# A change to a kernel

A Trainium2 kernel in Tile for eight cores. Each change is traced through the code before it is run; then its result is given, and at the end why.

## The inputs

From the reference program:

~~~python
kernel_name = 'mk_prb_d1_jaxref_r4_57c1df'
_drawn_inputs = setup_float32
def setup_float32(seed: int=0):
    np.random.seed(seed)
    _w = jnp.asarray
    def _L0_attn_setup():
        import jax, jax.numpy as jnp
        import numpy as np
        HEADS = 16
        DIM_HEAD = 64
        B, T, C = (4, 512, 256)
        def apply_rope(x):
            d = x.shape[-1]
            seq_len = x.shape[1]
            inv_freq = 1.0 / 10000.0 ** (jnp.arange(0, d, 2, dtype=jnp.float32) / d)
            pos = jnp.arange(seq_len, dtype=jnp.float32)
            ang = pos[:, None] * inv_freq[None, :]
            sin = jnp.sin(ang)[None]
            cos = jnp.cos(ang)[None]
            x1, x2 = (x[..., 0::2], x[..., 1::2])
            rot = jnp.stack([x1 * cos - x2 * sin, x1 * sin + x2 * cos], axis=-1)
            return rot.reshape(x.shape)
        key = jax.random.key(0)
        ks = jax.random.split(key, 6)
        inner = HEADS * DIM_HEAD
        w = 0.02
        return {'x': jax.random.normal(ks[0], (B, T, C), dtype=jnp.float32), 'Wq': jax.random.normal(ks[1], (C, inner), dtype=jnp.float32) * w, 'Wk': jax.random.normal(ks[2], (C, inner), dtype=jnp.float32) * w, 'Wv': jax.random.normal(ks[3], (C, inner), dtype=jnp.float32) * w, 'Wo': jax.random.normal(ks[4], (inner, C), dtype=jnp.float32) * w, 'bo': jnp.zeros((C,), dtype=jnp.float32)}
    _L0_attn_in = _L0_attn_setup()
    def _L0_ffn_setup():
        import jax, jax.numpy as jnp
        import numpy as np
        B, S, D, E, H, K = (64, 512, 256, 32, 1024, 8)
        key = jax.random.key(0)
        k0, k1, k2, k3 = jax.random.split(key, 4)
        x = jax.random.normal(k0, (B, S, D), jnp.float32)
        gate_w = jax.random.normal(k1, (E, D), jnp.float32) * (1.0 / np.sqrt(D))
        gate_b = jnp.zeros((E,), jnp.float32)
        w1 = jax.random.normal(k2, (E, D + 1, H), jnp.float32) * (1.0 / np.sqrt(D + 1))
        w2 = jax.random.normal(k3, (E, H + 1, D), jnp.float32) * (1.0 / np.sqrt(H + 1))
        return {'x': x, 'gate_w': gate_w, 'gate_b': gate_b, 'w1': w1, 'w2': w2}
    _L0_ffn_in = _L0_ffn_setup()
    _d = {'L0_attn_x': _L0_attn_in['x'], 'L0_attn_Wq': _L0_attn_in['Wq'], 'L0_attn_Wk': _L0_attn_in['Wk'], 'L0_attn_Wv': _L0_attn_in['Wv'], 'L0_attn_Wo': _L0_attn_in['Wo'], 'L0_attn_bo': _L0_attn_in['bo'], 'L0_ffn_gate_w': _L0_ffn_in['gate_w'], 'L0_ffn_gate_b': _L0_ffn_in['gate_b'], 'L0_ffn_w1': _L0_ffn_in['w1'], 'L0_ffn_w2': _L0_ffn_in['w2']}
    _x0 = _d['L0_attn_x']
    _d['L0_attn_x'] = jax.random.normal(jax.random.fold_in(jax.random.key(0), 1), (4, 1024, 256), dtype=_x0.dtype)
    del _x0
    return _d
def setup_float32(seed=0):
    import zlib
    import numpy as np
    out = dict(_drawn_inputs(seed))
    spreads = {'L0_attn_bo': (0.0, 0.1), 'L0_ffn_gate_b': (0.0, 0.1)}
    factors = {'L0_attn_Wq': 8.0, 'L0_attn_Wk': 8.0, 'L0_attn_Wv': 3.311, 'L0_attn_Wo': 3.303}
    for name, (base, spread) in spreads.items():
        noise = np.random.default_rng([zlib.crc32(name.encode()), seed]).standard_normal(out[name].shape)
        drawn = base * np.exp(spread * noise) if base else spread * noise
        out[name] = jnp.asarray(drawn.astype(out[name].dtype))
    for name, factor in factors.items():
        out[name] = (out[name] * factor).astype(out[name].dtype)
    return out
def setup_inputs():
    return {k: jnp.asarray(v).astype(jnp.bfloat16) for k, v in setup_float32(0).items()}
~~~

## The kernel

This version passes the check below.

~~~python
import numpy as np
import concourse.bass as bass
import concourse.tile as tile
from concourse import mybir
BF = mybir.dt.bfloat16
F32 = mybir.dt.float32
ALU = mybir.AluOpType
ACTF = mybir.ActivationFunctionType
def input_shard_spec():
    return {
        "L0_attn_x": (("core_a", "core_b"), None, None),
        "L0_attn_Wq": (None, "hbm"),
        "L0_attn_Wk": (None, "hbm"),
        "L0_attn_Wv": (None, "hbm"),
        "L0_attn_Wo": ("hbm", None),
        "L0_ffn_gate_w": ("hbm", None),
        "L0_ffn_gate_b": ("hbm",),
        "L0_ffn_w1": (("hbm", "core_a", "core_b"), None, None),
        "L0_ffn_w2": (("hbm", "core_a", "core_b"), None, None),
    }
def _bf16(a):
    import ml_dtypes
    return np.ascontiguousarray(a.astype(ml_dtypes.bfloat16))
def _tables():
    d = np.arange(128) % 64
    inv = 1.0 / 10000.0 ** ((2.0 * (d // 2)) / 64.0)
    ang = inv.astype(np.float32)[:, None] * np.arange(1024, dtype=np.float32)[None, :]
    sign = np.where(d % 2 == 0, -1.0, 1.0)[:, None]
    return _bf16(np.stack([np.cos(ang), np.sin(ang) * sign], axis=1))
def kernel(tc, ins, outs):
    nc = tc.nc
    x_d = ins["L0_attn_x"]
    out_d = outs[0]
    T, C, HD = 1024, 256, 512
    NT = 8
    tab_d = nc.inline_tensor(_tables(), name="ropetab")
    id_d = nc.inline_tensor(_bf16(np.eye(128)), name="identm")
    from contextlib import ExitStack
    es = ExitStack()
    with es:
        cpool = es.enter_context(tc.tile_pool(name="const", bufs=1))
        wpool = es.enter_context(tc.tile_pool(name="work", bufs=2))
        ptpool = es.enter_context(tc.tile_pool(name="pt", bufs=3))
        ps2 = es.enter_context(tc.tile_pool(name="ps2", bufs=3, space=bass.MemoryType.PSUM))
        ps1 = es.enter_context(tc.tile_pool(name="ps1", bufs=2, space=bass.MemoryType.PSUM))
        def S2(dt=F32):
            return ps2.tile([128, 2, 512], F32, tag="s", name="s")
        def S1():
            return ps1.tile([128, 512], F32, tag="m", name="m")
        def S1b():
            return ps1.tile([128, 1024], BF, tag="m", name="mb")
        SP = mybir.EngineType.SP
        es.enter_context(tc.manual_schedule(engines={SP}))
        x_sb = cpool.tile([128, NT, C], BF, name="x_sb")
        x_v = x_d[:, :, :].rearrange("o (t p) c -> p (o t) c", p=128)
        ident = cpool.tile([128, 128], BF, name="ident")
        wq = cpool.tile([128, 2, HD], BF, name="wq")
        wk = cpool.tile([128, 2, HD], BF, name="wk")
        wv = cpool.tile([128, 2, HD], BF, name="wv")
        tab = cpool.tile([128, 2, T], BF, name="tab")
        gw = cpool.tile([16, C], BF, name="gw")
        gb = cpool.tile([16, 1], BF, name="gb")
        bo_b = cpool.tile([128, C], BF, name="bo_b")
        wo = cpool.tile([128, 4, C], BF, name="wo")
        w1 = cpool.tile([128, 4, 2, 1024], BF, name="w1")
        w1b = cpool.tile([4, 1024], BF, name="w1b")
        w2 = cpool.tile([128, 4, 8, C], BF, name="w2")
        w2b = cpool.tile([4, C], BF, name="w2b")
        def ldw(w, n):
            return dict(out=w[:], in_=ins["L0_attn_" + n][:, :].rearrange("(c p) n -> p c n", p=128))
        nc.sync.dma_start(out=x_sb[:, 0:2, :], in_=x_v[:, 0:2, :])
        nc.scalar.dma_start(out=ident[:], in_=id_d[:, :])
        nc.scalar.dma_start(**ldw(wq, "Wq"))
        nc.sync.dma_start(out=x_sb[:, 2:4, :], in_=x_v[:, 2:4, :])
        nc.sync.dma_start(**ldw(wk, "Wk"))
        nc.scalar.dma_start(out=tab[:], in_=tab_d[:, :, :])
        nc.sync.dma_start(**ldw(wv, "Wv"))
        nc.sync.dma_start(out=x_sb[:, 4:8, :], in_=x_v[:, 4:8, :])
        def load_late(g):
            if g == 0:
                nc.sync.dma_start(out=gw[:], in_=ins["L0_ffn_gate_w"][:, :])
                nc.sync.dma_start(out=gb[:], in_=ins["L0_ffn_gate_b"][:].unsqueeze(1))
                nc.sync.dma_start(out=bo_b[:], in_=ins["L0_attn_bo"][:].partition_broadcast(128))
                nc.sync.dma_start(out=w1b[:], in_=ins["L0_ffn_w1"][:, 256, :])
                nc.sync.dma_start(out=w2b[:], in_=ins["L0_ffn_w2"][:, 1024, :])
            if g == 1:
                nc.sync.dma_start(out=wo[:], in_=ins["L0_attn_Wo"][:, :].rearrange("(k p) n -> p k n", p=128))
            for e in (2 * (g % 2), 2 * (g % 2) + 1):
                if g < 2:
                    nc.sync.dma_start(out=w1[:, e], in_=ins["L0_ffn_w1"][e, 0:256, :].rearrange("(c p) h -> p c h", p=128))
                else:
                    nc.sync.dma_start(out=w2[:, e], in_=ins["L0_ffn_w2"][e, 0:1024, :].rearrange("(k p) o -> p k o", p=128))
        oneh = ident[0:4, 0:4].unsqueeze(2).to_broadcast([4, 4, 4])
        stats = cpool.tile([128, NT, 6], F32, name="stats")
        mv = cpool.tile([128, NT, 2], F32, name="mv")
        rstd = cpool.tile([128, NT], F32, name="rstd")
        nmr = cpool.tile([128, NT], F32, name="nmr")
        veps = cpool.tile([128, NT], F32, name="veps")
        mhalf = cpool.tile([128, 2], F32, name="mhalf")
        nc.gpsimd.memset(mhalf[:], -0.5)
        xn = cpool.tile([128, NT, C], BF, name="xn")
        xnT = cpool.tile([128, 2, T], BF, name="xnT")
        xb = cpool.tile([128, NT, C], F32, name="xb")
        qk = cpool.tile([128, 2, 4, T], BF, name="qk")
        v_sb = cpool.tile([128, NT, 8, 65], BF, name="v_sb")
        nc.gpsimd.memset(v_sb[:, :, :, 64:65], 1.0)
        def prep(k):
            sl = slice(2 * k, 2 * k + 2)
            tk = slice(256 * k, 256 * k + 256)
            for t in (2 * k, 2 * k + 1):
                nc.vector.bn_stats(out=stats[:, t, :], in_=x_sb[:, t, :])
            for t in (2 * k, 2 * k + 1):
                nc.vector.bn_aggr(out=mv[:, t, :], in_=stats[:, t, :])
            nc.vector.tensor_scalar(out=veps[:, sl], in0=mv[:, sl, 1], scalar1=1e-5, scalar2=None, op0=ALU.add)
            nc.gpsimd.tensor_tensor(out=rstd[:, sl], in0=veps[:, sl], in1=mhalf[:], op=ALU.pow)
            nc.vector.scalar_tensor_tensor(out=nmr[:, sl], in0=mv[:, sl, 0], scalar=-1.0, in1=rstd[:, sl], op0=ALU.mult, op1=ALU.mult)
            for t in (2 * k, 2 * k + 1):
                nc.vector.tensor_scalar(out=xn[:, t, :], in0=x_sb[:, t, :], scalar1=rstd[:, t:t + 1], scalar2=nmr[:, t:t + 1], op0=ALU.mult, op1=ALU.add)
            tp = S1b()
            for c in range(2):
                for i2 in range(2):
                    o = (c * 2 + i2) * 128
                    nc.tensor.transpose(out=tp[:, o:o + 128], in_=xn[:, 2 * k + i2, c * 128:(c + 1) * 128], identity=ident[:])
            nc.vector.tensor_copy(out=xnT[:, :, tk], in_=tp[:, 0:512].rearrange("p (c t) -> p c t", c=2))
            for qi, w in enumerate((wq, wk)):
                ps = S2()
                pv = ps[:].rearrange("p a (b t) -> p (a b) t", b=2)
                for p in range(4):
                    for c in range(2):
                        nc.tensor.matmul(pv[:, p, :], w[:, c, p * 128:(p + 1) * 128], xnT[:, c, tk], start=(c == 0), stop=(c == 1))
                xt = wpool.tile([128, 4, 256], BF, tag="xt", name="xt")
                nc.scalar.copy(out=xt[:], in_=pv)
                xr = wpool.tile([128, 4, 256], BF, tag="xr", name="xr")
                nc.sync.dma_start(out=xr[0::2], in_=xt[1::2])
                nc.sync.dma_start(out=xr[1::2], in_=xt[0::2])
                t1 = wpool.tile([128, 4, 256], BF, tag="t1", name="t1")
                nc.vector.tensor_tensor(out=t1[:], in0=xt[:], in1=tab[:, 0, tk].unsqueeze(1).to_broadcast([128, 4, 256]), op=ALU.mult)
                t2 = wpool.tile([128, 4, 256], BF, tag="t2", name="t2")
                nc.vector.tensor_tensor(out=t2[:], in0=xr[:], in1=tab[:, 1, tk].unsqueeze(1).to_broadcast([128, 4, 256]), op=ALU.mult)
                nc.vector.tensor_tensor(out=qk[:, qi, :, tk], in0=t1[:], in1=t2[:], op=ALU.add)
            ps = S2()
            for i2 in range(2):
                t = 2 * k + i2
                for c in range(2):
                    nc.tensor.matmul(ps[:, i2, :], xnT[:, c, t * 128:(t + 1) * 128], wv[:, c, :], start=(c == 0), stop=(c == 1))
            nc.scalar.copy(out=v_sb[:, sl, :, 0:64], in_=ps[:].rearrange("p i (h d) -> p i h d", h=8))
        def prep_res(k):
            for t in (2 * k, 2 * k + 1):
                nc.gpsimd.tensor_tensor(out=xb[:, t, :], in0=x_sb[:, t, :], in1=bo_b[:], op=ALU.add)
        o_sb = cpool.tile([128, NT, HD], BF, name="o_sb")
        rec = cpool.tile([128, 4, 4, 4], F32, name="rec")
        def scores(k, p):
            pt = ptpool.tile([128, 2, 1920], BF, tag="pt", name="pt")
            for u in range(k + 1):
                ps = S2()
                for jj in range(2):
                    j = 2 * u + jj
                    q0 = 256 * k + (128 if j == 2 * k + 1 else 0)
                    N = 256 * (k + 1) - q0
                    for h in range(2):
                        r = slice(64 * h, 64 * h + 64)
                        nc.tensor.matmul(ps[:, h, jj * 256:jj * 256 + N], qk[r, 1, p, j * 128:(j + 1) * 128], qk[r, 0, p, q0:q0 + N], start=True, stop=True)
                W = 512 if u < k else 384
                nc.scalar.activation(out=pt[:, :, 512 * u:512 * u + W], in_=ps[:, :, 0:W], func=ACTF.Exp, scale=0.125)
            b = 512 * k
            for h in range(2):
                dv = pt[:, h, b:b + 512].rearrange("p (j x) -> p j x", j=2)[:, :, 0:128] if k < 3 else None
                if dv is None:
                    for jj in range(2):
                        nc.gpsimd.affine_select(out=pt[:, h, b + 256 * jj:b + 256 * jj + 128], in_=pt[:, h, b + 256 * jj:b + 256 * jj + 128], pattern=[[1, 128]], compare_op=ALU.is_ge, fill=0.0, base=0, channel_multiplier=-1)
                else:
                    nc.gpsimd.affine_select(out=dv, in_=dv, pattern=[[0, 2], [1, 128]], compare_op=ALU.is_ge, fill=0.0, base=0, channel_multiplier=-1)
            return pt
        def av(k, p, pt):
            ps = S1()
            pv = ps[:, 0:260].rearrange("p (n d) -> p n d", n=4)
            for i2 in range(2):
                i = 2 * k + i2
                for h in range(2):
                    for j in range(i + 1):
                        o = j * 256 + (128 if (i2 == 1 and j <= 2 * k) else 0)
                        nc.tensor.matmul(pv[:, i2 * 2 + h, :], pt[:, h, o:o + 128], v_sb[:, j, 2 * p + h, :], start=(j == 0), stop=(j == i))
            nc.vector.reciprocal(out=rec[:, p, k, :].unsqueeze(2), in_=pv[:, :, 64:65])
            nc.vector.tensor_tensor(
                out=o_sb[:, 2 * k:2 * k + 2, 128 * p:128 * p + 128].rearrange("p i (h d) -> p i h d", h=2),
                in0=pv[:, :, 0:64].rearrange("p (i h) d -> p i h d", i=2),
                in1=rec[:, p, k, :].rearrange("p (i h) -> p i h", i=2).unsqueeze(3).to_broadcast([128, 2, 2, 64]),
                op=ALU.mult)
        mT = cpool.tile([128, T], BF, name="mT")
        oT = cpool.tile([128, C], BF, name="oT")
        nc.gpsimd.memset(mT[:], 0.0)
        nc.gpsimd.memset(oT[:], 0.0)
        m_tok = cpool.tile([128, NT, 16], BF, name="m_tok")
        snd1 = cpool.tile([128, 8, 8], BF, name="snd1")
        rcv1 = cpool.tile([128, 8, 8], BF, name="rcv1")
        snd2 = cpool.tile([128, 8, 8], BF, name="snd2")
        rcv2 = cpool.tile([128, 8, 8], BF, name="rcv2")
        def routing():
            gwT = cpool.tile([128, 2, 16], BF, name="gwT")
            tp = S1b()
            for c in range(2):
                nc.tensor.transpose(out=tp[:, c * 16:(c + 1) * 16], in_=gw[:, c * 128:(c + 1) * 128], identity=ident[0:16, 0:16])
            nc.vector.tensor_copy(out=gwT[:].rearrange("p c e -> p (c e)"), in_=tp[:, 0:32])
            gbf = cpool.tile([16, 1], F32, name="gbf")
            nc.vector.tensor_copy(out=gbf[:], in_=gb[:])
            rt = cpool.tile([16, 3, T], F32, name="rt")
            lg, ex, rp, sel = rt[:, 0, :], rt[:, 1, :], rt[:, 2, :], rt[:, 2, :]
            ps = S2()
            for n in range(2):
                for c in range(2):
                    nc.tensor.matmul(ps[0:16, n, :], gwT[:, c, :], xnT[:, c, n * 512:(n + 1) * 512], start=(c == 0), stop=(c == 1))
            nc.scalar.activation(out=lg.rearrange("p (a b) -> p a b", a=2), in_=ps[0:16, :, :], func=ACTF.Identity, bias=gbf[:])
            mx = cpool.tile([16, 8], F32, name="mx")
            nc.vector.max(out=mx[:], in_=lg)
            nmx = cpool.tile([16, 1], F32, name="nmx")
            nc.vector.tensor_scalar(out=nmx[:], in0=mx[:, 0:1], scalar1=-1.0, scalar2=None, op0=ALU.mult)
            sm = cpool.tile([16, 1], F32, name="sm")
            nc.scalar.activation(out=ex, in_=lg, func=ACTF.Exp, bias=nmx[:], accum_out=sm[:])
            nc.vector.match_replace(out=rp, in_to_replace=mx[:], in_values=lg, imm_value=-3.0e38)
            nc.vector.tensor_tensor(out=sel, in0=lg, in1=rp, op=ALU.not_equal)
            rs = cpool.tile([16, 1], F32, name="rs")
            nc.vector.reciprocal(out=rs[:], in_=sm[:])
            nc.vector.scalar_tensor_tensor(out=mT[0:16, :], in0=ex, scalar=rs[:], in1=sel, op0=ALU.mult, op1=ALU.mult)
            ps = S1()
            for t in range(NT):
                nc.tensor.matmul(ps[:, t * 16:(t + 1) * 16], mT[:, t * 128:(t + 1) * 128], ident[:, 0:16], start=True, stop=True)
            nc.vector.tensor_copy(out=m_tok[:].rearrange("p t e -> p (t e)"), in_=ps[:, 0:128])
            ps = S1()
            for c in range(2):
                for t in range(NT):
                    nc.tensor.matmul(ps[:, c * 16:(c + 1) * 16], xn[:, t, c * 128:(c + 1) * 128], m_tok[:, t, :], start=(t == 0), stop=(t == NT - 1))
            for hh in range(2):
                nc.vector.tensor_copy(
                    out=snd1[:].rearrange("p (b s) (c e) -> p b s c e", s=2, c=2)[:, :, hh],
                    in_=ps[:, 0:32].rearrange("p (c b e) -> p b c e", c=2, b=4))
        def ffn(hh_v, cc, sem2):
            mt = cpool.tile([128, 2, 4, 4], BF, name="mt")
            nc.vector.tensor_copy(
                out=mt[:].rearrange("p c e b -> p b c e").unsqueeze(2),
                in_=rcv1[:].rearrange("p (b s) (c e) -> p b s c e", s=2, c=2)[:, :, bass.ds(hh_v, 1)])
            ps = S1()
            for k in range(8):
                nc.tensor.matmul(ps[:, k * 16:(k + 1) * 16], w1b[:, k * 128:(k + 1) * 128], oneh, start=True, stop=False, skip_group_check=True)
            for e in range(4):
                for k in range(8):
                    o = (k * 4 + e) * 4
                    for c in range(2):
                        nc.tensor.matmul(ps[:, o:o + 4], w1[:, e, c, k * 128:(k + 1) * 128], mt[:, c, e, :], start=False, stop=(c == 1), skip_group_check=True)
            hT = cpool.tile([128, 128], BF, name="hT")
            nc.scalar.activation(out=hT[:], in_=ps[:, 0:128], func=ACTF.Gelu)
            ps = S1()
            for c in range(2):
                nc.tensor.matmul(ps[:, c * 16:(c + 1) * 16], w2b[:, c * 128:(c + 1) * 128], oneh, start=True, stop=False, skip_group_check=True)
            for c in range(2):
                for e in range(4):
                    o = (c * 4 + e) * 4
                    for k in range(8):
                        nc.tensor.matmul(ps[:, o:o + 4], w2[:, e, k, c * 128:(c + 1) * 128], hT[:, (k * 4 + e) * 4:(k * 4 + e) * 4 + 4], start=False, stop=(k == 7), skip_group_check=True)
            for hh in range(2):
                nc.vector.tensor_copy(
                    out=snd2[:].rearrange("p (b s) (c e) -> p b s c e", s=2, c=2)[:, :, hh],
                    in_=ps[:, 0:32].rearrange("p (c e b) -> p b c e", c=2, e=4))
        def ffn_back(hh_v):
            orv = cpool.tile([128, 2, 4, 4], BF, name="orv")
            nc.vector.tensor_copy(
                out=orv[:].rearrange("p c b e -> p b c e").unsqueeze(2),
                in_=rcv2[:].rearrange("p (b s) (c e) -> p b s c e", s=2, c=2)[:, :, bass.ds(hh_v, 1)])
            tp = S1b()
            for c in range(2):
                nc.tensor.transpose(out=tp[0:16, c * 128:(c + 1) * 128], in_=orv[:, c].rearrange("p b e -> p (b e)"), identity=ident[:])
            nc.vector.tensor_copy(out=oT[0:16, :], in_=tp[0:16, 0:256])
        part = cpool.tile([128, NT, C], BF, name="part")
        def finish_tile(i, last=False):
            tp = S1b()
            for p in range(4):
                nc.tensor.transpose(out=tp[:, p * 128:(p + 1) * 128], in_=o_sb[:, i, p * 128:(p + 1) * 128], identity=ident[:])
            ot = wpool.tile([128, 4, 128], BF, tag="ot", name="ot")
            if last and i % 2 == 1:
                nc.scalar.copy(out=ot[:].rearrange("p k q -> p (k q)"), in_=tp[:, 0:512])
            else:
                nc.vector.tensor_copy(out=ot[:].rearrange("p k q -> p (k q)"), in_=tp[:, 0:512])
            ps = S2() if last else S1()
            pv = ps[:, 0, 0:C] if last else ps[:, 0:C]
            for p in range(4):
                nc.tensor.matmul(pv, ot[:, p, :], wo[:, p, :], start=(p == 0), stop=False)
            nc.tensor.matmul(pv, mT[:, i * 128:(i + 1) * 128], oT[:], start=False, stop=True)
            nc.vector.scalar_tensor_tensor(out=part[:, i, :], in0=xb[:, i, :], scalar=0.5, in1=pv, op0=ALU.mult, op1=ALU.add)
        allp = cpool.tile([128, 4, 8, 2, C], BF, name="allp")
        pid = nc.vector.partition_id()
        hh_v = nc.vector.snap(pid % 2)
        o_v = out_d[:, :, :].rearrange("b (t p) c -> p b t c", p=128)
        with tc.collective(replica_groups=[list(range(8))], shared_outs=[rcv1[:], rcv2[:], allp[:]], sems=6) as cc:
            sems = cc.sems
            def finish(k):
                for i in (2 * k, 2 * k + 1):
                    finish_tile(i, last=(k == 3))
                cc.remote_dma_broadcast_einops(allp[:, k], part[:, 2 * k:2 * k + 2, :], remote_sem=sems[2 + k], repeat="R p t c -> S p R t c")
            def collect(k):
                cc.wait_inc(sems[2 + k], 16, acquire=[allp[:, k]])
                fo = wpool.tile([128, 4, 2, C], BF, tag="fo", name="fo")
                av_ = allp[:, k].rearrange("p (b s) t c -> p b s t c", s=2)
                nc.vector.tensor_tensor(out=fo[:], in0=av_[:, :, 0], in1=av_[:, :, 1], op=ALU.add)
                for t2 in range(2):
                    (nc.sync if t2 == 0 else nc.scalar).dma_start(out=o_v[:, :, 2 * k + t2, :], in_=fo[:, :, t2, :])
            prev = [None]
            def attn(k):
                for p in range(4):
                    pt = scores(k, p)
                    if prev[0] is not None:
                        av(*prev[0])
                    prev[0] = (k, p, pt)
            prep(0)
            prep(1)
            load_late(0)
            attn(0)
            prep(2)
            load_late(1)
            attn(1)
            prep(3)
            load_late(2)
            load_late(3)
            routing()
            cc.remote_dma_broadcast_einops(rcv1[:], snd1[:], remote_sem=sems[0], rearrange="R p S f -> S p R f")
            attn(2)
            for k in range(4):
                prep_res(k)
            cc.wait_inc(sems[0], 16, acquire=[rcv1[:]])
            ffn(hh_v, cc, sems[1])
            cc.remote_dma_broadcast_einops(rcv2[:], snd2[:], remote_sem=sems[1], rearrange="R p S f -> S p R f")
            for p in range(2):
                pt = scores(3, p)
                av(*prev[0])
                prev[0] = (3, p, pt)
            cc.wait_inc(sems[1], 16, acquire=[rcv2[:]])
            ffn_back(hh_v)
            finish(0)
            finish(1)
            for p in range(2, 4):
                pt = scores(3, p)
                av(*prev[0])
                prev[0] = (3, p, pt)
            finish(2)
            collect(0)
            collect(1)
            av(*prev[0])
            finish(3)
            collect(2)
            collect(3)
~~~

## The check

Each version is built for the chip and then run in the instruction-level simulator with its race detector on. The run must end, and the outputs must be finite and agree with the reference within bounds. A version can fail by a data race, a semaphore race, a deadlock, NaN or inf, wrong values, a read of memory that it has not written, or a refusal by the build. The simulator fills memory that was never written with NaN and refuses most reads of bytes that still belong to an earlier tile. Tile gives a tile its slot at its first write; tiles of one tag take their slots in the order in which the code first writes them, while other ready work may be reordered; a deadlock over slots is found when the kernel is built. The race detector takes semaphore waits and drains, with what follows from them, as order. Queue order serves between TensorE's matmuls and transposes, except in the row-tile case below; on another engine it does not order a compute instruction's write after an earlier compute instruction's read, whatever the distance. It also counts as data races, when nothing orders them, two engines on one PSUM bank and 32-partition quadrant, reads included; two matmuls from different row tiles of one tiling mode into one bank and quadrant; and two Pool instructions in which different Q7 cores both read or both write the same 16 partitions, the cores being counted from each operand's start partition. A wait on an engine's compute instruction covers its earlier compute instructions. Most reads of SBUF or PSUM bytes last written under another tensor's name are refused, padding included.

## Change 1, to the kernel above

~~~diff
--- before.py
+++ after.py
@@ -2,6 +2,8 @@
 import concourse.bass as bass
 import concourse.tile as tile
 from concourse import mybir
+from concourse.libnrt import get_dma_mask_from_physical, PhysicalAddress
+from concourse.replica_groups import logical_to_physical_core_id
 BF = mybir.dt.bfloat16
 F32 = mybir.dt.float32
 ALU = mybir.AluOpType
@@ -294,9 +296,18 @@
             def finish(k):
                 for i in (2 * k, 2 * k + 1):
                     finish_tile(i, last=(k == 3))
-                cc.remote_dma_broadcast_einops(allp[:, k], part[:, 2 * k:2 * k + 2, :], remote_sem=sems[2 + k], repeat="R p t c -> S p R t c")
+                for arm in tc.SwitchCoreId([mybir.EngineType.Pool], n=256):
+                    me = arm.logical % 8
+                    base = arm.logical - me
+                    node = arm.node_id_4
+                    dst = logical_to_physical_core_id(base, node)
+                    pa = PhysicalAddress.from_phys(dst, node_id=node)
+                    cc.remote_dma(allp[:, k, me], part[:, 2 * k:2 * k + 2, :], remote_sem=sems[2 + k], pid=pa.pnc, routing_id=pa.rid,
+                                  dma_engine_mask=get_dma_mask_from_physical(arm.pa.phys, dst))
+                    if me == 0:
+                        tot = sum(get_dma_mask_from_physical(logical_to_physical_core_id(base + r, node), dst).bit_count() for r in range(8))
+                        cc.wait_inc(sems[2 + k], tot, acquire=[allp[:, k]])
             def collect(k):
-                cc.wait_inc(sems[2 + k], 16, acquire=[allp[:, k]])
                 fo = wpool.tile([128, 4, 2, C], BF, tag="fo", name="fo")
                 av_ = allp[:, k].rearrange("p (b s) t c -> p b s t c", s=2)
                 nc.vector.tensor_tensor(out=fo[:], in0=av_[:, :, 0], in1=av_[:, :, 1], op=ALU.add)
~~~

### Trace

1. The diff, hunk by hunk.
 - Imports: two helper names, `get_dma_mask_from_physical` with `PhysicalAddress`, and `logical_to_physical_core_id`.
 - `finish(k)`: the broadcast of `part[:, 2k:2k+2, :]` into `allp[:, k]` becomes a switch on the Pool engine over core ids. Each arm issues one `cc.remote_dma` into `allp[:, k, me]` with `sems[2 + k]`, and only the arm with `me == 0` waits.
 - `collect(k)`: `cc.wait_inc(sems[2 + k], 16, acquire=[allp[:, k]])` is removed. The add and the two output DMAs per k stay.
 - No pool tag, PSUM bank or tile size changes.

2. Shapes of the new transfer. `allp` is `[128, 4, 8, 2, 256]` in BF. `allp[:, k, me]` is therefore `[128, 2, 256]`, and `part[:, 2k:2k+2, :]` is `[128, 2, 256]` in BF. For k=0, me=0 the slot is `allp[:, 0, 0]`, fed by tiles 0 and 1. For k=1, me=3 it is `allp[:, 1, 3]`, fed by tiles 2 and 3. For k=3, me=7 it is `allp[:, 3, 7]`, fed by tiles 6 and 7. The index stays below 8 and the dtypes agree, so the operands match. Both ends are SBUF, which a DMA can reach.

3. Destination of the transfer. The lines are `me = arm.logical % 8`, `base = arm.logical - me` and `dst = logical_to_physical_core_id(base, node)`. With the group on logical cores 0 to 7:
 - Core 0: me=0, base=0, dst is the physical id of core 0.
 - Core 3: me=3, base=0, same dst.
 - Core 7: me=7, base=0, same dst.

 Does any arm name another destination? `pid=pa.pnc, routing_id=pa.rid` both come from that one `dst`, and there is no loop over receivers around `cc.remote_dma`. The `range(8)` in `tot` only counts senders. All eight transfers thus land on core 0. The replaced call had `repeat="R p t c -> S p R t c"`, which gave every receiver S the slices of all senders R.

4. Contents of `allp` on each core after `finish(0)`. On core 0, slots 0 to 7 of `allp[:, 0]` are each written by one sender, so no two writes overlap. On cores 1 to 7, a search for another writer finds `allp` only at its allocation, in `shared_outs`, in the remote DMA, in the `acquire` of the `me == 0` arm, and in the read in `collect`. There is no memset, whereas `mT` and `oT` do have theirs. `cpool` has one buffer and `allp` its own name, so no earlier contents are defined under that name. On cores 1 to 7 nothing writes `allp`.

5. Do cores 1 to 7 read it? `collect(k)` sits outside the switch. It runs `nc.vector.tensor_tensor(out=fo[:], in0=av_[:, :, 0], in1=av_[:, :, 1], op=ALU.add)` with `av_ = allp[:, k].rearrange(...)`. The only partition-id value, `hh_v`, selects halves in `ffn` and `ffn_back`; it guards nothing here. So core 1 at `collect(0)` reads all of `allp[:, 0, 0:8]`, 8 × 2 × 256 elements per partition, none of them ever written. The same happens for k = 1, 2 and 3. `fo` then goes to `o_v[:, :, 2 * k + t2, :]` on each of those cores. This holds on every schedule, since no later transfer would supply the bytes.

6. Could the missing wait merely make this a race on cores 1 to 7? A race on these reads of `allp` needs another access to the same bytes. All remote writes target core 0, so there is no competing write to order. The fault is absent data, which the simulator holds as NaN.

7. The wait on core 0. `tot` sums the bit counts of the masks from eight senders to `dst`, and each sender passes the mask for its own pair. For r=0 that is the core's own pair, for r=3 the pair (3, 0), for r=7 the pair (7, 0). The sum agrees with one increment per engine in each mask. Whether `cc.remote_dma` increments so is not printed; the earlier constant 16 belongs to a different call and does not contradict this count. The Trainium skill's DMA page says that only the full completion count means that all data has landed, and a wait for all eight contributions follows that. Each k has its own semaphore, `sems[2]` to `sems[5]`, so increments of different k cannot mix.

8. Ordering on core 0. The wait is now on Pool inside `finish(k)`, with `acquire=[allp[:, k]]`; the reader is VectorE in `collect(k)`. The acquire is recorded as an access to the tile, and Tile adds semaphores for dependencies between engines. The read then follows the Pool wait there.

9. Could the wait on Pool deadlock? In `finish(0)`, core 0 issues its own transfer before waiting. Cores 1 to 7 reach their `finish(0)` after the exchanges on `sems[0]` and `sems[1]`, which core 0 sent before `finish(0)` in code order. They need nothing from core 0 after that point. For k=1 the argument repeats, and for k=3 there is no later exchange. The `affine_select` work of `scores(3, 2)` and `scores(3, 3)` is only delayed behind the wait on core 0. No cycle appears in the printed order.

10. Source lifetime. `part` has one slot per tile i and no slot is rewritten, so a late send of `part[:, 0:2]` reads stable bytes. That concern ends here.

11. Builder risk. `SwitchCoreId` with n=256 unrolls many Pool arms, and the semantics of the new names are not printed. No printed rule refuses them, so a refusal is possible but not established.

12. Weighing. The certain fault is that of steps 3 to 5: partials are gathered on core 0 alone, while all eight cores still run `collect` and store the result. Cores 1 to 7 add bytes nobody wrote. The reported sign could be NaN in the add or output, since unwritten memory is NaN-filled, but the cause met first is the read of never-written `allp`. An increment or build problem ranks below it. A pass would need those cores' reads to go unexamined. The forecast is a failure at `collect(0)` on a core other than 0.

Verdict before the run: it reads memory that it has not written, or goes out of bounds (chance of passing: 10 in 100).

### Result

The version read memory that it had not written, or went out of bounds.

~~~text
concourse.bass_interp.WorkerFailure: Worker process crashed during simulation: 2 (exit code 1), 3 (exit code 1), 6 (exit code 1), 7 (exit code 1), 8 (exit code 1)
Worker 2 raised RuntimeError: Attempt to read data for sbuf tensor allp_158 (id: 41) accessed memory that's uninitialized
(The other workers' errors are in this exception's `raised`, and on stderr.)
~~~

## Why change 1 failed

Another version passed the same check. Against the failing version:

~~~diff
--- before.py
+++ after.py
@@ -308,11 +308,14 @@
                         tot = sum(get_dma_mask_from_physical(logical_to_physical_core_id(base + r, node), dst).bit_count() for r in range(8))
                         cc.wait_inc(sems[2 + k], tot, acquire=[allp[:, k]])
             def collect(k):
-                fo = wpool.tile([128, 4, 2, C], BF, tag="fo", name="fo")
-                av_ = allp[:, k].rearrange("p (b s) t c -> p b s t c", s=2)
-                nc.vector.tensor_tensor(out=fo[:], in0=av_[:, :, 0], in1=av_[:, :, 1], op=ALU.add)
-                for t2 in range(2):
-                    (nc.sync if t2 == 0 else nc.scalar).dma_start(out=o_v[:, :, 2 * k + t2, :], in_=fo[:, :, t2, :])
+                E = mybir.EngineType
+                for arm in tc.SwitchCoreId([E.DVE, E.SP, E.Activation], n=256):
+                    if arm.logical % 8 == 0:
+                        fo = wpool.tile([128, 4, 2, C], BF, tag="fo", name="fo")
+                        av_ = allp[:, k].rearrange("p (b s) t c -> p b s t c", s=2)
+                        nc.vector.tensor_tensor(out=fo[:], in0=av_[:, :, 0], in1=av_[:, :, 1], op=ALU.add)
+                        for t2 in range(2):
+                            (nc.sync if t2 == 0 else nc.scalar).dma_start(out=o_v[:, :, 2 * k + t2, :], in_=fo[:, :, t2, :])
             prev = [None]
             def attn(k):
                 for p in range(4):
~~~

The rule comes from the message: a read by VectorE of SBUF bytes never written is refused. The change replaces a broadcast with `cc.remote_dma(allp[:, k, me], ..., pid=pa.pnc, routing_id=pa.rid, ...)`, where `dst = logical_to_physical_core_id(base, node)`. For logical cores 0 to 7 `base` is 0, so all eight slices land on core 0. `collect(k)` still runs everywhere, and its `tensor_tensor` reads all of `allp[:, k]`.

Cores 1 to 7 do not hang first. `cc.wait_inc` only announces a count, and the join of the switch pads the other arms up to `tot`, so their reads go ahead onto bytes nobody wrote. The message names `allp_158`. That the read is in `collect(0)`, and that the workers count from 1, is likely.

In the passing kernel the same reads were protected by `repeat="R p t c -> S p R t c"`, which filled every receiver's eight slots.

The repair's `if arm.logical % 8 == 0:` leaves the add and the stores on core 0, the only core with data, which removes the bad read rather than hiding it. Cores 1 to 7 then store nothing, and the check accepted that.

On a chip (not run) cores 1 to 7 would add whatever bytes lay there and store them. Whether that spoils the result depends on where each core's output lives, which is not printed.

The trace in hindsight. Steps 3 to 5 decided it: one destination, no other writer, an unguarded reader.

Step 8 is false in "The wait is now on Pool inside `finish(k)`" and "The read then follows the Pool wait": `cc.wait_inc` by default executes nothing, and the dependent read itself waits for the count. Step 9 is false for the same reason in "only delayed behind the wait on core 0": Pool is not held, so `affine_select` is not delayed. Step 1 has the same error in "only the arm with `me == 0` waits": that arm only announces a count, and no arm waits for that count in `finish(k)`.

The trace never asked what count the reads on cores 1 to 7 wait for; the join's padding answers it.

The result settles two doubts: step 11's possible refusal, since the build went through, and step 12's "could be NaN", since the read was refused. Step 7 left the increments of `cc.remote_dma` as unprinted; the passing version keeps `tot` unchanged.

To carry over. When a broadcast to all cores becomes a send to one core, check that every later reader of the receive buffer is confined to that core. A count announced in one arm of a switch does not supply the data on the others.
